# Setup rework of a two-layer hypergraph-conv kernel: W2 scaling, row sums, centring and transposes redistributed over the engines, with an earlier edge-weight load

A Trainium2 kernel in raw Bass, reviewed for correctness before it was run.

## The reference

~~~python
import numpy as np
import jax
import jax.numpy as jnp
def _softmax(x, axis=-1):
    return jax.nn.softmax(x, axis=axis)
def _gelu(x):
    return jax.nn.gelu(x, approximate=True)
def _silu(x):
    return jax.nn.silu(x)
def _sigmoid(x):
    return jax.nn.sigmoid(x)
def _layernorm(x, axis=-1, eps=1e-05):
    m = jnp.mean(x, axis=axis, keepdims=True)
    v = jnp.var(x, axis=axis, keepdims=True)
    return (x - m) / jnp.sqrt(v + eps)
def _scatter_add(tgt, idx, src, axis=0):
    return tgt.at[idx].add(src)
def _segment_sum(src, seg, n):
    return jax.ops.segment_sum(src, seg, n)
kernel_name = 'mk_adj_resnorm_d1_adj_r2_4248be'
def setup_inputs(seed: int=0):
    np.random.seed(seed)
    _w = jnp.asarray
    def _rec_inputs():
        import jax
        import jax.numpy as jnp
        _gk = jax.random.key(seed)
        x = 7.22e-05 + 1 * jax.random.normal(jax.random.fold_in(_gk, 1), (32, 256, 256), jnp.float32)
        _a = jax.random.bernoulli(jax.random.fold_in(_gk, 2), 0.0078125, (32, 256, 256))
        _a = jnp.logical_or(_a, jnp.swapaxes(_a, -1, -2))
        _a = jnp.logical_or(_a, jnp.eye(256, dtype=bool))
        _af = _a.astype(jnp.float32)
        _af = _af * jax.random.uniform(jax.random.fold_in(_gk, 3), (32, 256, 256), jnp.float32, 0.05, 1)
        adj = _af
        return (x, adj)
    x, adj = _rec_inputs()
    def _L0_gnn_setup():
        import jax, jax.numpy as jnp
        import numpy as np
        EPS_LN = 1e-05
        def hypergraph_conv(x, adj, W, b):
            N, C, _ = adj.shape
            H = (adj != 0).astype(x.dtype)
            w = adj.reshape(N, -1)[:, :C]
            xw = jnp.einsum('ncd,hd->nch', x, W)
            Dn = jnp.einsum('nce,ne->nc', H, w)
            Dn = jnp.where(Dn > 0, 1.0 / Dn, 0.0)
            Be = H.sum(axis=1)
            Be = jnp.where(Be > 0, 1.0 / Be, 0.0)
            m = Be[:, :, None] * jnp.einsum('nce,nch->neh', H, xw)
            out = Dn[:, :, None] * jnp.einsum('nce,neh->nch', H, m)
            return out + b
        def layer_norm(x, g, b):
            mu = jnp.mean(x, axis=-1, keepdims=True)
            var = jnp.var(x, axis=-1, keepdims=True)
            return (x - mu) * jax.lax.rsqrt(var + EPS_LN) * g + b
        key = jax.random.key(seed)
        ks = jax.random.split(key, 4)
        N, C, Din, Dh, Dout = (16, 512, 256, 512, 256)
        x = jax.random.normal(ks[0], (N, C, Din), dtype=jnp.float32)
        adj = jax.random.uniform(ks[1], (N, C, C), dtype=jnp.float32, minval=0.1, maxval=1.0)
        W1 = jax.random.normal(ks[2], (Dh, Din), dtype=jnp.float32) * (1.0 / np.sqrt(Din))
        b1 = jnp.zeros((Dh,), dtype=jnp.float32)
        gamma = jnp.ones((Dh,), dtype=jnp.float32)
        beta = jnp.zeros((Dh,), dtype=jnp.float32)
        W2 = jax.random.normal(ks[3], (Dout, Dh), dtype=jnp.float32) * (1.0 / np.sqrt(Dh))
        b2 = jnp.zeros((Dout,), dtype=jnp.float32)
        return {'x': x, 'adj': adj, 'W1': W1, 'b1': b1, 'gamma': gamma, 'beta': beta, 'W2': W2, 'b2': b2}
    _L0_gnn_all = _L0_gnn_setup()
    _L0_gnn_in = {k: v for k, v in _L0_gnn_all.items() if k in ('W1', 'b1', 'gamma', 'beta', 'W2', 'b2')}
    del _L0_gnn_all
    return {'x': x, 'adj': adj, 'L0_gnn_W1': _L0_gnn_in['W1'], 'L0_gnn_b1': _L0_gnn_in['b1'], 'L0_gnn_gamma': _L0_gnn_in['gamma'], 'L0_gnn_beta': _L0_gnn_in['beta'], 'L0_gnn_W2': _L0_gnn_in['W2'], 'L0_gnn_b2': _L0_gnn_in['b2']}
def reference(x, adj, L0_gnn_W1, L0_gnn_b1, L0_gnn_gamma, L0_gnn_beta, L0_gnn_W2, L0_gnn_b2):
    import jax
    import jax.numpy as jnp
    def _L0_gnn_ref(x, adj, W1, b1, gamma, beta, W2, b2):
        import jax, jax.numpy as jnp
        import numpy as np
        EPS_LN = 1e-05
        def hypergraph_conv(x, adj, W, b):
            N, C, _ = adj.shape
            H = (adj != 0).astype(x.dtype)
            w = adj.reshape(N, -1)[:, :C]
            xw = jnp.einsum('ncd,hd->nch', x, W)
            Dn = jnp.einsum('nce,ne->nc', H, w)
            Dn = jnp.where(Dn > 0, 1.0 / Dn, 0.0)
            Be = H.sum(axis=1)
            Be = jnp.where(Be > 0, 1.0 / Be, 0.0)
            m = Be[:, :, None] * jnp.einsum('nce,nch->neh', H, xw)
            out = Dn[:, :, None] * jnp.einsum('nce,neh->nch', H, m)
            return out + b
        def layer_norm(x, g, b):
            mu = jnp.mean(x, axis=-1, keepdims=True)
            var = jnp.var(x, axis=-1, keepdims=True)
            return (x - mu) * jax.lax.rsqrt(var + EPS_LN) * g + b
        h = jax.nn.relu(hypergraph_conv(x, adj, W1, b1))
        h = layer_norm(h, gamma, beta)
        y = hypergraph_conv(h, adj, W2, b2)
        return y + x
    x = _layernorm(x + _L0_gnn_ref(x, adj, L0_gnn_W1, L0_gnn_b1, L0_gnn_gamma, L0_gnn_beta, L0_gnn_W2, L0_gnn_b2), axis=-1)
    return x
_drawn_inputs = setup_inputs
def setup_inputs(seed=0):
    import zlib
    import numpy as np
    out = dict(_drawn_inputs(seed))
    spreads = {'L0_gnn_b1': (0.0, 0.1),
     'L0_gnn_gamma': (1.0, 0.2),
     'L0_gnn_beta': (0.0, 0.1),
     'L0_gnn_b2': (0.0, 0.1)}
    factors = {}
    for name, (base, spread) in spreads.items():
        noise = np.random.default_rng([zlib.crc32(name.encode()), seed]).standard_normal(out[name].shape)
        drawn = base * np.exp(spread * noise) if base else spread * noise
        out[name] = jnp.asarray(drawn.astype(out[name].dtype))
    for name, factor in factors.items():
        out[name] = (out[name] * factor).astype(out[name].dtype)
    return out
~~~

## The kernel before

This version passed the check below.

Parts that the change does not touch are left out, as marked.

~~~python
from contextlib import ExitStack
import concourse.bass as bass
from concourse import mybir
ALU = mybir.AluOpType
ACT = mybir.ActivationFunctionType
F32 = mybir.dt.float32
F32R = mybir.dt.float32r
BF16 = mybir.dt.bfloat16
AX_X = mybir.AxisListType.X
P = 128
EPS = 1e-5
TINY = 1.1754944e-38
SUMS = 32
def hypergraph_resnorm_kernel(nc, x, adj, W1, b1, gamma, beta, W2, b2, out):
    N, C, DI = x.shape
    DH = W1.shape[0]
    DO = W2.shape[0]
    CT, ET, DT, HT_, OT = C // P, C // P, DI // P, DH // P, DO // P
    assert C == 2 * P and DI == DO == 2 * P and DH == 4 * P and N % 2 == 0 and N >= 12
    x_rows = x.rearrange("n (p t) d -> n p t d", t=CT)
    adj_rows = adj.rearrange("n (p t) e -> n p t e", t=CT)
    out_rows = out.rearrange("n (p t) d -> n p t d", t=CT)
    with ExitStack() as ctx:
        def sb(name, shape, dt=F32):
            return ctx.enter_context(nc.sbuf_tensor(name, shape, dt))
        def bank(name, shape):
            return ctx.enter_context(nc.psum_tensor(name, shape, F32))
        def sem(name):
            return ctx.enter_context(nc.semaphore(name))
        ident = sb("ident", [P, P])
        ident_b = sb("ident_b", [P, P], BF16)
        ones = sb("ones", [P, P])
        eps = sb("eps", [P, 1])
        w1_in = sb("w1_in", [P, HT_, DI])
        w2_in = sb("w2_in", [P, OT, DH])
        gamma_all = sb("gamma_all", [P, DH])
        beta_all = sb("beta_all", [P, DH])
        wrow_in = sb("wrow_in", [N, C])
        b1_all = sb("b1_all", [P, DH])
        b2_all = sb("b2_all", [P, DO])
        edge_w = sb("edge_w", [P, ET, N, 2], F32R)
        w1_hi = sb("w1_hi", [P, DT, DH], F32R)
        w1_lo = sb("w1_lo", [P, DT, DH], F32R)
        w2_g = sb("w2_g", [P, OT, DH])
        w2_part = sb("w2_part", [P, OT, DH // SUMS])
        w2_mean = sb("w2_mean", [P, OT])
        w2_shift = sb("w2_shift", [P, OT])
        w2_c = sb("w2_c", [P, OT, DH])
        w2_b = sb("w2_b", [P, OT, DH])
        beta_col = sb("beta_col", [P, OT])
        beta_rep = sb("beta_rep", [P, OT, P])
        w2_hi = sb("w2_hi", [P, HT_, DO], F32R)
        w2_lo = sb("w2_lo", [P, HT_, DO], F32R)
        beta_w2 = sb("beta_w2", [P, DO])
        x_in = [sb(f"x_in{j}", [P, CT, DI]) for j in range(2)]
        adj_in = [sb(f"adj_in{j}", [P, CT, C]) for j in range(2)]
        res = [sb(f"res{j}", [P, CT, DO]) for j in range(2)]
        t_sb = [sb(f"t_sb{j}", [P, CT, DO]) for j in range(2)]
        out_sb = [sb(f"out_sb{j}", [P, CT, DO]) for j in range(2)]
        a_hi = [sb(f"a_hi{j}", [P, CT, C], F32R) for j in range(2)]
        a_lo = [sb(f"a_lo{j}", [P, CT, C], F32R) for j in range(2)]
        node_inv = [sb(f"node_inv{j}", [P, CT]) for j in range(2)]
        h = sb("h", [P, CT, C], BF16)
# ... lines 64 to 78 left out
        p_lo = sb("p_lo", [P, DT, C], F32R)
        v = sb("v", [P, CT, DH])
        r = sb("r", [P, CT, DH])
        st = sb("st", [P, 2 * CT, 6])
        mv = sb("mv", [P, 2 * CT, 2])
# ... lines 84 to 99 left out
        ts = ctx.enter_context(nc.psum_tensor("ts", [P, 1024], BF16))
# ... lines 101 to 111 left out
        beta_ps = qs[:, 0:DO]
        s_wrow = sem("s_edge_weights_loaded")
        s_w1 = sem("s_w1_loaded")
        s_w2 = sem("s_w2_loaded")
        s_gamma = sem("s_gamma_loaded")
        s_beta = sem("s_beta_loaded")
        s_b1 = sem("s_b1_loaded")
        s_b2 = sem("s_b2_loaded")
        s_zeroed = sem("s_zeroed")
        s_ones = sem("s_ones_made")
        s_const = sem("s_const_made")
        s_root = sem("s_root_taken")
        s_ewT = sem("s_edge_w_transposed")
        s_ewh = sem("s_edge_w_hi")
        s_ewl = sem("s_edge_w_lo")
        s_w1T = sem("s_w1_transposed")
        s_w1h = sem("s_w1_hi")
        s_w1l = sem("s_w1_lo")
        s_w2g = sem("s_w2_gamma")
        s_w2s = sem("s_w2_sums")
        s_w2c = sem("s_w2_centred")
        s_w2T = sem("s_w2_transposed")
        s_w2h = sem("s_w2_hi")
        s_w2l = sem("s_w2_lo")
        s_w2b = sem("s_w2_beta")
        s_bsum = sem("s_beta_sums")
        s_brep = sem("s_beta_rep")
        s_bT = sem("s_beta_w2_spread")
        s_bw2 = sem("s_beta_w2")
        x_loaded = [sem(f"x_loaded{j}") for j in range(2)]
        adj_loaded = [sem(f"adj_loaded{j}") for j in range(2)]
        out_stored = [sem(f"out_stored{j}") for j in range(2)]
        h_done = sem("h_done")
        edge_w_done = sem("edge_w_done")
        T_done = sem("T_done")
        A_tile = sem("A_tile")
        P_done = sem("P_done")
        Z_tile = sem("Z_tile")
# ... lines 150 to 189 left out
        def known(m, j):
            return not isinstance(m, int) or 0 <= 2 * m + j < N
        def ones_(m, j):
            return 2 * m + (j + 1)
# ... lines 194 to 197 left out
        def wait(eng, s, value):
            if not isinstance(value, int) or value > 0:
                eng.wait_ge(s, value)
        def run(eng, slot, setup=None, ahead=2):
            slot(-1, 0)
            if setup:
# ... lines 204 to 212 left out
            for m in range(whole, N // 2):
                slot(m, 0)
                slot(m, 1)
            slot(N // 2, 0)
            slot(N // 2, 1)
        block = ctx.enter_context(nc.Block())
        @block.sync
        def _(sp):
            def load_x(m, j):
                if known(m, j):
                    sp.dma_start(x_in[j % 2][:, :, :], x_rows[2 * m + j]).then_inc(x_loaded[j % 2], 16)
            def load_adj(m, j):
                if known(m, j):
                    sp.dma_start(adj_in[j % 2][:, :, :], adj_rows[2 * m + j]).then_inc(adj_loaded[j % 2], 16)
            def rows(a):
                return a.rearrange("(a d) -> a d", a=1).broadcast_to([P, a.shape[0]])
            load_adj(0, 0)
            load_x(0, 0)
            sp.dma_start(w1_in[:, :, :], W1.rearrange("(k p) d -> p k d", p=P)).then_inc(s_w1, 16)
            sp.dma_start(wrow_in[:, :], adj[:, 0, :]).then_inc(s_wrow, 16)
            sp.dma_start(w2_in[:, :, :], W2.rearrange("(k p) h -> p k h", p=P)).then_inc(s_w2, 16)
            sp.dma_start(gamma_all[:, :], rows(gamma)).then_inc(s_gamma, 16)
            load_adj(0, 1)
            sp.dma_start(b2_all[:, :], rows(b2)).then_inc(s_b2, 16)
            sp.dma_start(b1_all[:, :], rows(b1)).then_inc(s_b1, 16)
            sp.dma_start(beta_all[:, :], rows(beta)).then_inc(s_beta, 16)
            load_x(0, 1)
            def slot(m, j):
                if known(m, j + 4) and known(m, j + 2):
                    wait(sp, h_done, ones_(m, j + 2))
                    load_adj(m, j + 4)
                if known(m, j + 3) and known(m, j + 1):
                    wait(sp, x_hi_done, ones_(m, j + 1))
                    wait(sp, x_lo_done, ones_(m, j + 1))
                    wait(sp, x2_done, ones_(m, j + 1))
                    load_x(m, j + 3)
                if known(m, j - 2):
                    wait(sp, out_tile, tiles(m, j - 2, 1))
                    sp.dma_start(out_rows[2 * m + (j - 2)], out_sb[j % 2][:, :, :]) \
                      .then_inc(out_stored[j % 2], 16)
            run(sp, slot, ahead=4)
            sp.wait_ge(out_stored[0], 16 * (N // 2))
            sp.wait_ge(out_stored[1], 16 * (N // 2))
        @block.tensor
        def _(pe):
# ... lines 258 to 279 left out
            def aggregate_x(m, j):
# ... lines 281 to 286 left out
                for k in range(DT):
                    at = slice(k * P, (k + 1) * P)
                    for t in range(CT):
                        for xx in (x_hi, x_lo):
                            pe.matmul(p_ps[:, k, :], xx[:, t, at], a_hi[n][:, t, :],
                                      start=(t == 0 and xx is x_hi), stop=False)
                    for t in range(CT):
                        if k == 0 and t == 1:
                            wait(pe, a_lo_tile, tiles(m, j, 1))
                        ins = pe.matmul(p_ps[:, k, :], x_hi[:, t, at], a_lo[n][:, t, :], start=False,
                                        stop=(t == CT - 1))
                ins.then_inc(P_done, 1)
            def hidden(m, j):
                wait(pe, p_hi_done, ones_(m, j))
                wait(pe, r_lo_tile, tiles(m, j - 1, 1))
                for t in range(CT):
                    at = slice(t * P, (t + 1) * P)
                    for k in range(DT):
                        for w in (w1_hi, w1_lo):
                            pe.matmul(z_ps[t][:, :], p_hi[:, k, at], w[:, k, :],
                                      start=(k == 0 and w is w1_hi), stop=False)
                    if t == 0:
                        wait(pe, p_lo_done, ones_(m, j))
# ... lines 310 to 313 left out
            def transpose_r(m, j):
                wait(pe, v_tile, tiles(m, j, 1))
                for t in range(CT):
                    wait(pe, r_tile, tiles(m, j, t))
                    for k in range(HT_):
                        ins = pe.transpose(r_ps[k // 2][:, k % 2, t * P:(t + 1) * P],
                                           r[:, t, k * P:(k + 1) * P], ident[:, :])
                        if t == CT - 1 and k % 2:
                            ins.then_inc(R_half, 1)
            def project(m, j, t):
                wait(pe, y_tile, tiles(m, j - 1, t))
                at = slice(t * P, (t + 1) * P)
                for k in range(HT_):
                    if t == 0 and k % 2 == 0:
                        wait(pe, r_hi_tile, tiles(m, j, k // 2))
                    for w in (w2_hi, w2_lo):
                        pe.matmul(y_ps[t], r_hi[:, k, at], w[:, k, :],
                                  start=(k == 0 and w is w2_hi), stop=False)
                for k in range(HT_):
                    if t == 0 and k % 2 == 0:
                        wait(pe, r_lo_tile, tiles(m, j, k // 2))
                    ins = pe.matmul(y_ps[t], r_lo[:, k, at], w2_hi[:, k, :], start=False,
                                    stop=(k == HT_ - 1))
                ins.then_inc(Y_tile, 1)
            def aggregate_y(m, j):
# ... lines 339 to 341 left out
                for t in range(CT):
                    at = slice(t * P, (t + 1) * P)
                    for k in range(CT):
                        for a in (a_hi, a_lo):
                            pe.matmul(q_ps[:, t, :], a[n][:, k, at], y_hi[:, k, :],
                                      start=(k == 0 and a is a_hi), stop=False)
                    if t == 0:
                        wait(pe, y_lo_tile, tiles(m, j, 1))
# ... lines 350 to 353 left out
            def setup():
                pe.wait_ge(s_wrow, 16)
                for k in range(ET):
                    ins = pe.transpose(wcol_ps[:, k, :], wrow_in[:, k * P:(k + 1) * P], ident[0:N, 0:N])
                ins.then_inc(s_ewT, 1)
                pe.wait_ge(s_w1, 16)
# ... lines 360 to 364 left out
                pe.wait_ge(s_ewl, 1)
            def setup_w2():
                pe.wait_ge(s_w2c, OT)
                for k in range(HT_):
                    for o in range(OT):
                        ins = pe.transpose(w2_ps[k // 2][:, k % 2, o * P:(o + 1) * P],
                                           w2_c[:, o, k * P:(k + 1) * P], ident[:, :])
                    if k % 2:
                        ins.then_inc(s_w2T, 1)
            def setup_beta():
                pe.wait_ge(s_brep, OT)
                for o in range(OT):
                    ins = pe.transpose(beta_ps[:, o * P:(o + 1) * P], beta_rep[:, o, :], ident[:, :])
                ins.then_inc(s_bT, 1)
            def slot(m, j):
                if known(m, j):
                    if isinstance(m, int) and 2 * m + j == 0:
                        pe.wait_ge(s_w1h, DT)
                        pe.wait_ge(s_w1l, DT)
                    hidden(m, j)
                if known(m, j - 1):
                    if isinstance(m, int) and 2 * m + j == 1:
                        pe.wait_ge(s_bw2, 1)
                    aggregate_y(m, j - 1)
                if known(m, j + 1):
                    build_a(m, j + 1)
                if known(m, j):
                    transpose_r(m, j)
                if known(m, j + 2):
                    transpose_h(m, j + 2)
                if known(m, j + 1):
                    aggregate_x(m, j + 1)
                if isinstance(m, int) and 2 * m + j == -1:
                    setup_w2()
                if isinstance(m, int) and 2 * m + j == 0:
                    pe.wait_ge(s_w2h, 2)
                    pe.wait_ge(s_w2l, 2)
                if known(m, j):
                    project(m, j, 0)
                if isinstance(m, int) and 2 * m + j == 0:
                    setup_beta()
                if known(m, j):
                    project(m, j, 1)
            pe.wait_ge(s_const, 3)
            run(pe, slot, setup)
        @block.vector
        def _(dve):
            def setup():
                dve.wait_ge(s_ewT, 1)
                dve.tensor_copy(edge_w[:, :, :, 0], wcol_ps).then_inc(s_ewh, 1)
                dve.wait_ge(s_ewh, 1)
                dve.tensor_tensor(edge_w[:, :, :, 1], wcol_ps, edge_w[:, :, :, 0].bitcast(F32),
                                  ALU.subtract).then_inc(s_ewl, 1)
                for d in range(DT):
                    dve.wait_ge(s_w1h, d + 1)
                    dve.tensor_tensor(w1_lo[:, d, :], w1_ps[d][:, :], w1_hi[:, d, :].bitcast(F32),
                                      ALU.subtract).then_inc(s_w1l, 1)
            def setup_w2_rows():
                dve.wait_ge(s_w2, 16)
                dve.wait_ge(s_gamma, 16)
                for o in range(OT):
                    dve.tensor_tensor(w2_g[:, o, :], w2_in[:, o, :], gamma_all[:, :],
                                      ALU.mult).then_inc(s_w2g, 1)
            def setup_w2_centre():
                dve.wait_ge(s_w2g, OT)
                dve.tensor_reduce(w2_part[:, :, :], w2_g[:, :, :].rearrange("p o (a b) -> p o a b", b=SUMS),
                                  AX_X, ALU.add).then_inc(s_w2s, 1)
                dve.wait_ge(s_w2s, 1)
                dve.tensor_reduce(w2_mean[:, :], w2_part[:, :, :], AX_X, ALU.add).then_inc(s_w2s, 1)
                dve.wait_ge(s_w2s, 2)
                dve.tensor_scalar(w2_shift[:, :], w2_mean[:, :], -1.0 / DH, None, ALU.mult).then_inc(s_w2s, 1)
                dve.wait_ge(s_w2s, 3)
                for o in range(OT):
                    dve.tensor_scalar(w2_c[:, o, :], w2_g[:, o, :], w2_shift[:, o:o + 1], None,
                                      ALU.add).then_inc(s_w2c, 1)
            def setup_w2():
                for k in range(2):
                    dve.wait_ge(s_w2h, k + 1)
                    dve.tensor_tensor(w2_lo[:, 2 * k:2 * k + 2, :], w2_ps[k],
                                      w2_hi[:, 2 * k:2 * k + 2, :].bitcast(F32),
                                      ALU.subtract).then_inc(s_w2l, 1)
            def setup_beta_row():
                dve.wait_ge(s_bT, 1)
                dve.tensor_copy(beta_w2[:, :], beta_ps).then_inc(s_bw2, 1)
            def conv1_out(m, j, t):
                if t == 0:
                    wait(dve, node_inv_done, ones_(m, j))
                    wait(dve, R_half, tiles(m, j - 1, 1))
                    if isinstance(m, int) and 2 * m + j == 0:
                        dve.wait_ge(s_b1, 16)
                wait(dve, r_tile, tiles(m, j - 1, t))
                wait(dve, Z_tile, tiles(m, j, t))
                dve.scalar_tensor_tensor(v[:, t, :], z_ps[t][:, :], node_inv[j % 2][:, t:t + 1],
                                         b1_all[:, :], ALU.mult, ALU.add).then_inc(v_tile, 1)
            def stats1(m, j, t):
                wait(dve, r_tile, tiles(m, j, t))
# ... lines 461 to 486 left out
            def newton1(m, j):
# ... lines 488 to 490 left out
                dve.scalar_tensor_tensor(newton_a[:, a:b], mv[:, a:b, 1], EPS, sd_inv[:, a:b],
                                         ALU.add, ALU.mult).then_inc(newton_a_done, 1)
            def newton2(m, j):
                a, b = columns(m, j)
                wait(dve, newton_a_done, ones_(m, j))
                wait(dve, rstd_done, ones_(m, j - 1))
                dve.scalar_tensor_tensor(newton_b[:, a:b], newton_a[:, a:b], -0.5, sd_inv[:, a:b],
                                         ALU.mult, ALU.mult).then_inc(newton_b_done, 1)
            def newton3(m, j):
                a, b = columns(m, j)
# ... lines 501 to 504 left out
                dve.scalar_tensor_tensor(rstd[:, a:b], newton_b[:, a:b], 1.5, sd_inv[:, a:b],
                                         ALU.add, ALU.mult).then_inc(rstd_done, 1)
            def shifts(m, j):
                wait(dve, rstd_done, ones_(m, j))
                wait(dve, out_tile, tiles(m, j - 3, 1))
                dve.scalar_tensor_tensor(shift[:, :], mv[:, CT:, 0], -1.0, rstd[:, CT:],
                                         ALU.mult, ALU.mult).then_inc(shift_done, 1)
            def conv2_out(m, j, t):
                if t == 0:
# ... lines 514 to 516 left out
                dve.scalar_tensor_tensor(t_sb[j % 2][:, t, :], q_ps[:, t, :], node_inv[j % 2][:, t:t + 1],
                                         res[j % 2][:, t, :], ALU.mult, ALU.add).then_inc(t_tile, 1)
            def split_r(m, j, k):
                wait(dve, r_hi_tile, tiles(m, j, k))
# ... lines 521 to 529 left out
            def project_out(m, j, t):
                if t == 0:
                    wait(dve, rstd_done, ones_(m, j))
                if isinstance(m, int) and 2 * m + j == 0:
                    dve.wait_ge(s_bw2, 1)
                wait(dve, Y_tile, tiles(m, j, t))
                wait(dve, y_lo_tile, tiles(m, j - 1, t))
                wait(dve, y_hi_tile, tiles(m, j - 1, t))
                dve.scalar_tensor_tensor(y[:, t, :], y_ps[t], rstd[:, t:t + 1], beta_w2[:, :],
                                         ALU.mult, ALU.add).then_inc(y_tile, 1)
            def node_weight(m, j, t):
                wait(dve, a_hi_tile, tiles(m, j, t))
                wait(dve, node_inv_done, ones_(m, j - 1))
                dve.tensor_reduce(node_w[:, t:t + 1], d_ps[:, t, :], AX_X, ALU.add).then_inc(node_w_tile, 1)
            def node_guard(m, j):
                wait(dve, node_w_tile, tiles(m, j, 1))
                dve.tensor_scalar(node_w1[:, :], node_w[:, :], TINY, None, ALU.max).then_inc(node_w1_done, 1)
            def node_recip(m, j):
                wait(dve, node_w1_done, ones_(m, j))
                dve.reciprocal(node_r[:, :], node_w1[:, :]).then_inc(node_r_done, 1)
            def node_inverse(m, j):
                wait(dve, node_r_done, ones_(m, j))
                wait(dve, t_tile, tiles(m, j - 2, 1))
                dve.scalar_tensor_tensor(node_inv[j % 2][:, :], node_w[:, :], 0.0, node_r[:, :],
                                         ALU.is_gt, ALU.mult).then_inc(node_inv_done, 1)
            def incidence(m, j):
                wait(dve, adj_loaded[j % 2], loads(m, j))
                wait(dve, T_done, ones_(m, j - 1))
                dve.tensor_scalar(h[:, :, :], adj_in[j % 2][:, :, :], 0.0, None,
                                  ALU.not_equal).then_inc(h_done, 1)
            def edge_weight(m, j):
                if isinstance(m, int) and 2 * m + j == 0:
                    dve.wait_ge(s_ewl, 1)
                wait(dve, A_tile, tiles(m, j - 1, 1))
                if isinstance(m, int):
                    w = edge_w[:, :, 2 * m + j, :]
                else:
                    w = edge_w[:, :, bass.ds(2 * m + j, 1), :].rearrange("p k n h -> p k (n h)")
                dve.tensor_scalar(hb_hi[:, :, C:C + 2], w.bitcast(F32), 1.0, None, ALU.mult) \
                   .then_inc(edge_w_done, 1)
            def edge_guard(m, j):
                wait(dve, ht_tile, tiles(m, j, 1))
                dve.tensor_scalar(edge_n1[:, :], edge_n[:, :], 1.0, None, ALU.max).then_inc(edge_n1_done, 1)
            def edge_recip(m, j):
                wait(dve, edge_n1_done, ones_(m, j))
                dve.reciprocal(edge_inv[:, :], edge_n1[:, :]).then_inc(edge_inv_done, 1)
            def edge_split(m, j):
                wait(dve, edge_inv_done, ones_(m, j))
                dve.tensor_tensor(edge_inv_hi[:, :], edge_inv[:, :], ones[:, 0:ET],
                                   ALU.mult).then_inc(edge_hi_done, 1)
                wait(dve, edge_hi_done, ones_(m, j))
                dve.tensor_tensor(edge_inv_lo[:, :], edge_inv[:, :], edge_inv_hi[:, :].bitcast(F32),
                                   ALU.subtract).then_inc(edge_lo_done, 1)
            def hb_low(m, j):
                wait(dve, edge_lo_done, ones_(m, j))
                wait(dve, A_tile, tiles(m, j - 1, 1))
                dve.tensor_tensor(hb_lo[:, :, :], ht[:, :, :].bitcast(F32),
                                   edge_inv_lo[:, :].unsqueeze(2).broadcast_to([P, ET, C]),
                                   ALU.mult).then_inc(hb_lo_done, 1)
            def split_p(m, j):
                wait(dve, p_hi_done, ones_(m, j))
                wait(dve, Z_tile, tiles(m, j - 1, 1))
                dve.tensor_tensor(p_lo[:, :, :], p_ps, p_hi[:, :, :].bitcast(F32),
                                  ALU.subtract).then_inc(p_lo_done, 1)
            def slot(m, j):
                i = 2 * m + j if isinstance(m, int) else None
                rows = known(m, j) or known(m, j - 2)
                k = 2 * m + j - N + 1 if i else 0
                if known(m, j + 1):
                    edge_weight(m, j + 1)
                if known(m, j + 2):
                    incidence(m, j + 2)
                if i == -1:
                    setup_w2_rows()
                if known(m, j):
                    conv1_out(m, j, 0)
                    conv1_out(m, j, 1)
                    stats1(m, j, 0)
                    stats1(m, j, 1)
                if known(m, j + 1):
                    split_a(m, j + 1, 0)
                    node_weight(m, j + 1, 0)
                    split_a(m, j + 1, 1)
                    node_weight(m, j + 1, 1)
                if i == -1:
                    setup_w2_centre()
                if rows:
                    before_means(m, j)
                last = known(m, j - 1) and not known(m, j)
                if known(m, j - 1) and not last:
                    conv2_out(m, j - 1, 0)
                elif rows:
                    dve.memset(spare[:, k:k + 1], 0.0)
                if rows:
                    means(m, j)
                if known(m, j):
                    split_r(m, j, 0)
                if rows:
                    invert(m, j)
                if known(m, j):
                    split_r(m, j, 1)
                if rows:
                    newton1(m, j)
                if known(m, j - 1) and not last:
                    conv2_out(m, j - 1, 1)
                if rows:
                    newton2(m, j)
                if known(m, j + 2):
                    edge_guard(m, j + 2)
                if known(m, j + 1):
                    node_guard(m, j + 1)
                if rows:
                    newton3(m, j)
                if known(m, j + 2):
                    edge_recip(m, j + 2)
                if i == -2:
                    edge_split(m, j + 2)
                    hb_low(m, j + 2)
                if known(m, j + 1):
                    node_recip(m, j + 1)
                if i == 0:
                    setup_beta_row()
                if known(m, j):
                    project_out(m, j, 0)
                if known(m, j + 1):
                    split_p(m, j + 1)
                if known(m, j):
                    project_out(m, j, 1)
                if known(m, j - 2):
                    shifts(m, j)
                if known(m, j + 1):
                    node_inverse(m, j + 1)
                if i == -1:
                    setup_w2()
                if last:
                    conv2_out(m, j - 1, 0)
                    conv2_out(m, j - 1, 1)
                if known(m, j - 1):
                    stats2(m, j - 1, 0)
                    stats2(m, j - 1, 1)
            run(dve, slot, setup)
        @block.scalar
        def _(act):
            def setup():
                for d in range(DT):
                    act.wait_ge(s_w1T, d + 1)
                    act.copy(w1_hi[:, d, :], w1_ps[d][:, :]).then_inc(s_w1h, 1)
            def setup_w2():
                for k in range(2):
                    act.wait_ge(s_w2T, k + 1)
                    act.copy(w2_hi[:, 2 * k:2 * k + 2, :], w2_ps[k]).then_inc(s_w2h, 1)
            def setup_beta():
                act.wait_ge(s_w2b, OT)
                for o in range(OT):
                    act.activation(w2_b[:, o, :], w2_b[:, o, :], ACT.Copy,
                                   accum_out=beta_col[:, o:o + 1]).then_inc(s_bsum, 1)
            def incidence(m, j, k):
                if k == 0:
                    wait(act, T_done, ones_(m, j))
                    wait(act, A_tile, tiles(m, j - 1, 1))
                    wait(act, hb_lo_done, ones_(m, j - 1))
                    wait(act, hb_hi_done, ones_(m, j - 1))
                    wait(act, edge_n1_done, ones_(m, j - 1))
                act.activation(ht[:, k, :], t_ps[:, k, :], ACT.Copy,
                               accum_out=edge_n[:, k:k + 1]).then_inc(ht_tile, 1)
            def y_high(m, j, t):
                wait(act, y_tile, tiles(m, j, t))
# ... lines 697 to 729 left out
                wait(act, P_done, ones_(m, j - 1))
                act.copy(x_hi[:, :, :], x_in[j % 2][:, :, :]).then_inc(x_hi_done, 1)
            def double(m, j):
                wait(act, x_loaded[j % 2], loads(m, j))
                wait(act, res_done, ones_(m, j - 1))
                act.activation(x2[:, :, :], x_in[j % 2][:, :, :], ACT.Copy, scale=2.0).then_inc(x2_done, 1)
            def slot(m, j):
                if known(m, j):
                    relu(m, j, 0)
                i = 2 * m + j if isinstance(m, int) else None
                if known(m, j + 1) and i != -1:
                    x_high(m, j + 1)
                if known(m, j):
                    relu(m, j, 1)
                if known(m, j + 1):
                    a_high(m, j + 1, 0)
                    a_high(m, j + 1, 1)
                if known(m, j):
                    r_high(m, j, 0)
                    r_high(m, j, 1)
                if known(m, j) or known(m, j - 2):
                    deviations(m, j)
                if known(m, j + 2):
                    incidence(m, j + 2, 0)
                    incidence(m, j + 2, 1)
                if known(m, j + 1):
                    p_high(m, j + 1)
                if i == -2:
                    x_high(m, j + 2)
                if i == -1:
                    setup_w2()
                    setup_beta()
                if known(m, j + 1):
                    double(m, j + 1)
                if known(m, j):
                    y_high(m, j, 0)
                    y_high(m, j, 1)
                if known(m, j - 2):
                    normalise(m, j - 2, 0)
                    normalise(m, j - 2, 1)
            act.wait_ge(s_const, 3)
            act.activation(sd[:, :], ones[:, 0:2 * CT], ACT.Sqrt, bias=eps[:, 0:1]).then_inc(s_root, 1)
            act.wait_ge(s_root, 1)
            run(act, slot, setup)
        @block.gpsimd
        def _(pool):
            def setup_beta():
                pool.wait_ge(s_w2, 16)
                pool.wait_ge(s_beta, 16)
                for o in range(OT):
                    pool.tensor_tensor(w2_b[:, o, :], w2_in[:, o, :], beta_all[:, :],
                                       ALU.mult).then_inc(s_w2b, 1)
            def setup_beta_rep():
                pool.wait_ge(s_bsum, 2)
                for o in range(OT):
                    pool.tensor_scalar(beta_rep[:, o, :], ones[:, :], beta_col[:, o:o + 1], 1.0,
                                       ALU.mult, ALU.mult).then_inc(s_brep, 1)
            def y_low(m, j, t):
                wait(pool, y_hi_tile, tiles(m, j, t))
                wait(pool, y_tile, tiles(m, j, t))
                wait(pool, Q_done, ones_(m, j - 1))
                pool.tensor_tensor(y_lo[:, t, :], y[:, t, :], y_hi[:, t, :].bitcast(F32),
                                   ALU.subtract).then_inc(y_lo_tile, 1)
            def hb_high(m, j):
                wait(pool, edge_inv_done, ones_(m, j))
                wait(pool, ht_tile, tiles(m, j, 1))
                wait(pool, A_tile, tiles(m, j - 1, 1))
                pool.tensor_tensor(hb_hi[:, :, 0:C], ht[:, :, :].bitcast(F32),
                                   edge_inv[:, :].unsqueeze(2).broadcast_to([P, ET, C]),
                                   ALU.mult).then_inc(hb_hi_done, 1)
            def edge_split(m, j):
                wait(pool, edge_inv_done, ones_(m, j))
                pool.tensor_tensor(edge_inv_hi[:, :], edge_inv[:, :], ones[:, 0:ET],
                                   ALU.mult).then_inc(edge_hi_done, 1)
                wait(pool, edge_hi_done, ones_(m, j))
                pool.tensor_tensor(edge_inv_lo[:, :], edge_inv[:, :], edge_inv_hi[:, :].bitcast(F32),
                                   ALU.subtract).then_inc(edge_lo_done, 1)
            def hb_low(m, j):
                wait(pool, edge_lo_done, ones_(m, j))
                wait(pool, A_tile, tiles(m, j - 1, 1))
                pool.tensor_tensor(hb_lo[:, :, :], ht[:, :, :].bitcast(F32),
                                   edge_inv_lo[:, :].unsqueeze(2).broadcast_to([P, ET, C]),
                                   ALU.mult).then_inc(hb_lo_done, 1)
            def x_low(m, j):
                wait(pool, x_hi_done, ones_(m, j))
                wait(pool, x_loaded[j % 2], loads(m, j))
                wait(pool, P_done, ones_(m, j - 1))
                pool.tensor_tensor(x_lo[:, :, :], x_in[j % 2][:, :, :], x_hi[:, :, :].bitcast(F32),
                                   ALU.subtract).then_inc(x_lo_done, 1)
            def residual(m, j):
                if isinstance(m, int) and 2 * m + j == 0:
                    pool.wait_ge(s_b2, 16)
                wait(pool, x2_done, ones_(m, j))
                wait(pool, t_tile, tiles(m, j - 2, 1))
                pool.tensor_tensor(res[j % 2][:, :, :], x2[:, :, :],
                                   b2_all[:, :].unsqueeze(1).broadcast_to([P, CT, DO]),
                                   ALU.add).then_inc(res_done, 1)
            def slot(m, j):
                i = 2 * m + j if isinstance(m, int) else None
                if known(m, j + 1) and i != -1:
                    hb_low(m, j + 1)
                    x_low(m, j + 1)
                if i == -1:
                    setup_beta()
                if i == 0:
                    setup_beta_rep()
                if known(m, j):
                    residual(m, j)
                if known(m, j + 2):
                    hb_high(m, j + 2)
                if i == -2:
                    x_low(m, j + 2)
                elif known(m, j + 2):
                    edge_split(m, j + 2)
                if known(m, j):
                    y_low(m, j, 0)
                    y_low(m, j, 1)
            pool.memset(ident[:, :], 0.0).then_inc(s_zeroed, 1)
            pool.memset(ones[:, :], 1.0).then_inc(s_ones, 1)
            pool.wait_ge(s_zeroed, 1)
            pool.affine_select(out=ident[:, :], in_=ident[:, :], compare_op=ALU.not_equal, fill=1.0,
# ... lines 851 to 856 left out
_INS = ["x", "adj", "L0_gnn_W1", "L0_gnn_b1", "L0_gnn_gamma", "L0_gnn_beta", "L0_gnn_W2", "L0_gnn_b2"]
def kernel(**inputs):
# ... lines 859 to 864 left out
    for name in _INS:
        a = _np.ascontiguousarray(inputs[name])
        arrays[f"in_{name}_dram"] = a
        args.append(nc.dram_tensor(f"in_{name}_dram", a.shape, _mybir.dt.from_np(a.dtype),
                                   kind="ExternalInput").ap())
    shape = arrays["in_x_dram"].shape
    args.append(nc.dram_tensor("out_0_dram", shape, _mybir.dt.from_np(_np.dtype("float32")),
# ... lines 872 to 876 left out
~~~

## The change

The change shortens the kernel's prologue. The gamma scaling of W2 moves from VectorE to GpSimd, and the row sums become two ScalarE copies with an accumulator output. The transposes of the centred W2, with their hi and lo splits, move from slot -1 into slot 0 behind the first `hidden`. The edge-weight row is loaded earlier, and its first copy into `hb_hi` happens inside VectorE's setup, so the first `build_a` can start sooner.

~~~diff
--- before.py
+++ after.py
@@ -9,9 +9,8 @@
 AX_X = mybir.AxisListType.X
 P = 128
 EPS = 1e-5
 TINY = 1.1754944e-38
-SUMS = 32
 def hypergraph_resnorm_kernel(nc, x, adj, W1, b1, gamma, beta, W2, b2, out):
     N, C, DI = x.shape
     DH = W1.shape[0]
     DO = W2.shape[0]
@@ -41,10 +40,10 @@
         edge_w = sb("edge_w", [P, ET, N, 2], F32R)
         w1_hi = sb("w1_hi", [P, DT, DH], F32R)
         w1_lo = sb("w1_lo", [P, DT, DH], F32R)
         w2_g = sb("w2_g", [P, OT, DH])
-        w2_part = sb("w2_part", [P, OT, DH // SUMS])
-        w2_mean = sb("w2_mean", [P, OT])
+        w2_sum = sb("w2_sum", [P, OT])
+        w2_spare = sb("w2_spare", [P, DH])
         w2_shift = sb("w2_shift", [P, OT])
         w2_c = sb("w2_c", [P, OT, DH])
         w2_b = sb("w2_b", [P, OT, DH])
         beta_col = sb("beta_col", [P, OT])
@@ -128,8 +127,9 @@
         s_w1h = sem("s_w1_hi")
         s_w1l = sem("s_w1_lo")
         s_w2g = sem("s_w2_gamma")
         s_w2s = sem("s_w2_sums")
+        s_w2m = sem("s_w2_means")
         s_w2c = sem("s_w2_centred")
         s_w2T = sem("s_w2_transposed")
         s_w2h = sem("s_w2_hi")
         s_w2l = sem("s_w2_lo")
@@ -226,11 +226,11 @@
                     sp.dma_start(adj_in[j % 2][:, :, :], adj_rows[2 * m + j]).then_inc(adj_loaded[j % 2], 16)
             def rows(a):
                 return a.rearrange("(a d) -> a d", a=1).broadcast_to([P, a.shape[0]])
             load_adj(0, 0)
+            sp.dma_start(wrow_in[:, :], adj[:, 0, :]).then_inc(s_wrow, 16)
             load_x(0, 0)
             sp.dma_start(w1_in[:, :, :], W1.rearrange("(k p) d -> p k d", p=P)).then_inc(s_w1, 16)
-            sp.dma_start(wrow_in[:, :], adj[:, 0, :]).then_inc(s_wrow, 16)
             sp.dma_start(w2_in[:, :, :], W2.rearrange("(k p) h -> p k h", p=P)).then_inc(s_w2, 16)
             sp.dma_start(gamma_all[:, :], rows(gamma)).then_inc(s_gamma, 16)
             load_adj(0, 1)
             sp.dma_start(b2_all[:, :], rows(b2)).then_inc(s_b2, 16)
@@ -381,8 +381,10 @@
                     if isinstance(m, int) and 2 * m + j == 0:
                         pe.wait_ge(s_w1h, DT)
                         pe.wait_ge(s_w1l, DT)
                     hidden(m, j)
+                if isinstance(m, int) and 2 * m + j == 0:
+                    setup_w2()
                 if known(m, j - 1):
                     if isinstance(m, int) and 2 * m + j == 1:
                         pe.wait_ge(s_bw2, 1)
                     aggregate_y(m, j - 1)
@@ -393,10 +395,8 @@
                 if known(m, j + 2):
                     transpose_h(m, j + 2)
                 if known(m, j + 1):
                     aggregate_x(m, j + 1)
-                if isinstance(m, int) and 2 * m + j == -1:
-                    setup_w2()
                 if isinstance(m, int) and 2 * m + j == 0:
                     pe.wait_ge(s_w2h, 2)
                     pe.wait_ge(s_w2l, 2)
                 if known(m, j):
@@ -414,27 +414,17 @@
                 dve.tensor_copy(edge_w[:, :, :, 0], wcol_ps).then_inc(s_ewh, 1)
                 dve.wait_ge(s_ewh, 1)
                 dve.tensor_tensor(edge_w[:, :, :, 1], wcol_ps, edge_w[:, :, :, 0].bitcast(F32),
                                   ALU.subtract).then_inc(s_ewl, 1)
+                edge_weight(0, 0)
                 for d in range(DT):
                     dve.wait_ge(s_w1h, d + 1)
                     dve.tensor_tensor(w1_lo[:, d, :], w1_ps[d][:, :], w1_hi[:, d, :].bitcast(F32),
                                       ALU.subtract).then_inc(s_w1l, 1)
-            def setup_w2_rows():
-                dve.wait_ge(s_w2, 16)
-                dve.wait_ge(s_gamma, 16)
-                for o in range(OT):
-                    dve.tensor_tensor(w2_g[:, o, :], w2_in[:, o, :], gamma_all[:, :],
-                                      ALU.mult).then_inc(s_w2g, 1)
             def setup_w2_centre():
-                dve.wait_ge(s_w2g, OT)
-                dve.tensor_reduce(w2_part[:, :, :], w2_g[:, :, :].rearrange("p o (a b) -> p o a b", b=SUMS),
-                                  AX_X, ALU.add).then_inc(s_w2s, 1)
-                dve.wait_ge(s_w2s, 1)
-                dve.tensor_reduce(w2_mean[:, :], w2_part[:, :, :], AX_X, ALU.add).then_inc(s_w2s, 1)
-                dve.wait_ge(s_w2s, 2)
-                dve.tensor_scalar(w2_shift[:, :], w2_mean[:, :], -1.0 / DH, None, ALU.mult).then_inc(s_w2s, 1)
-                dve.wait_ge(s_w2s, 3)
+                dve.wait_ge(s_w2s, OT)
+                dve.tensor_scalar(w2_shift[:, :], w2_sum[:, :], -1.0 / DH, None, ALU.mult).then_inc(s_w2m, 1)
+                dve.wait_ge(s_w2m, 1)
                 for o in range(OT):
                     dve.tensor_scalar(w2_c[:, o, :], w2_g[:, o, :], w2_shift[:, o:o + 1], None,
                                       ALU.add).then_inc(s_w2c, 1)
             def setup_w2():
@@ -594,26 +584,25 @@
             def slot(m, j):
                 i = 2 * m + j if isinstance(m, int) else None
                 rows = known(m, j) or known(m, j - 2)
                 k = 2 * m + j - N + 1 if i else 0
-                if known(m, j + 1):
+                if known(m, j + 1) and i != -1:
                     edge_weight(m, j + 1)
                 if known(m, j + 2):
                     incidence(m, j + 2)
-                if i == -1:
-                    setup_w2_rows()
                 if known(m, j):
                     conv1_out(m, j, 0)
                     conv1_out(m, j, 1)
+                if i == 0:
+                    setup_w2()
+                if known(m, j):
                     stats1(m, j, 0)
                     stats1(m, j, 1)
                 if known(m, j + 1):
                     split_a(m, j + 1, 0)
                     node_weight(m, j + 1, 0)
                     split_a(m, j + 1, 1)
                     node_weight(m, j + 1, 1)
-                if i == -1:
-                    setup_w2_centre()
                 if rows:
                     before_means(m, j)
                 last = known(m, j - 1) and not known(m, j)
                 if known(m, j - 1) and not last:
@@ -646,8 +635,10 @@
                     edge_split(m, j + 2)
                     hb_low(m, j + 2)
                 if known(m, j + 1):
                     node_recip(m, j + 1)
+                if i == -1:
+                    setup_w2_centre()
                 if i == 0:
                     setup_beta_row()
                 if known(m, j):
                     project_out(m, j, 0)
@@ -658,10 +649,8 @@
                 if known(m, j - 2):
                     shifts(m, j)
                 if known(m, j + 1):
                     node_inverse(m, j + 1)
-                if i == -1:
-                    setup_w2()
                 if last:
                     conv2_out(m, j - 1, 0)
                     conv2_out(m, j - 1, 1)
                 if known(m, j - 1):
@@ -673,8 +662,14 @@
             def setup():
                 for d in range(DT):
                     act.wait_ge(s_w1T, d + 1)
                     act.copy(w1_hi[:, d, :], w1_ps[d][:, :]).then_inc(s_w1h, 1)
+            def setup_w2_rows():
+                act.wait_ge(s_w2g, OT)
+                for o in range(OT):
+                    act.activation(w2_spare[:, :], w2_g[:, o, :], ACT.Copy,
+                                   accum_out=w2_sum[:, o:o + 1]).then_inc(s_w2s, 1)
+                    act.wait_ge(s_w2s, o + 1)
             def setup_w2():
                 for k in range(2):
                     act.wait_ge(s_w2T, k + 1)
                     act.copy(w2_hi[:, 2 * k:2 * k + 2, :], w2_ps[k]).then_inc(s_w2h, 1)
@@ -743,22 +738,25 @@
                     relu(m, j, 1)
                 if known(m, j + 1):
                     a_high(m, j + 1, 0)
                     a_high(m, j + 1, 1)
+                if i == 0:
+                    setup_w2()
                 if known(m, j):
                     r_high(m, j, 0)
                     r_high(m, j, 1)
                 if known(m, j) or known(m, j - 2):
                     deviations(m, j)
                 if known(m, j + 2):
                     incidence(m, j + 2, 0)
                     incidence(m, j + 2, 1)
+                if i == -1:
+                    setup_w2_rows()
                 if known(m, j + 1):
                     p_high(m, j + 1)
                 if i == -2:
                     x_high(m, j + 2)
                 if i == -1:
-                    setup_w2()
                     setup_beta()
                 if known(m, j + 1):
                     double(m, j + 1)
                 if known(m, j):
@@ -772,10 +770,15 @@
             act.wait_ge(s_root, 1)
             run(act, slot, setup)
         @block.gpsimd
         def _(pool):
+            def setup_w2():
+                pool.wait_ge(s_w2, 16)
+                pool.wait_ge(s_gamma, 16)
+                for o in range(OT):
+                    pool.tensor_tensor(w2_g[:, o, :], w2_in[:, o, :], gamma_all[:, :],
+                                       ALU.mult).then_inc(s_w2g, 1)
             def setup_beta():
-                pool.wait_ge(s_w2, 16)
                 pool.wait_ge(s_beta, 16)
                 for o in range(OT):
                     pool.tensor_tensor(w2_b[:, o, :], w2_in[:, o, :], beta_all[:, :],
                                        ALU.mult).then_inc(s_w2b, 1)
@@ -829,8 +832,9 @@
                 if known(m, j + 1) and i != -1:
                     hb_low(m, j + 1)
                     x_low(m, j + 1)
                 if i == -1:
+                    setup_w2()
                     setup_beta()
                 if i == 0:
                     setup_beta_rep()
                 if known(m, j):
~~~

## The check

The check is the build for the chip, then a run in the instruction-level simulator with its race detector on. The run must end, and the outputs must be finite and agree with the reference within bounds. The ways it can end:

A. it passes
B. a data race: two accesses to the same memory (SBUF, PSUM or DRAM) that nothing orders, a PSUM bank conflict among them
C. a semaphore race: a wait that different increments can meet, or an increment or clear that is not ordered with a wait and can change what the wait sees
D. deadlock or hang: instructions wait on each other for ever, whether the build finds the cycle, the simulator stops, or the run times out
E. NaN or inf turns up in an output or on the way
F. wrong values: finite, but they differ from the reference by more than the check allows
G. a read of memory that was never written or still holds another tile's data, or an access out of bounds
H. the build refuses the kernel: no space, an operand or instruction that the hardware rules do not allow, or a check of the builder such as low-precision accumulation
I. the chip stops the program with an error

## The review, before the run

Slots are numbered i = 2m+j. The prologue runs i = -2, the setup functions, i = -1, then i = 0.

**W2 PSUM banks (least trusted).** The definition of `w2_ps` is among the left-out lines, so its banks must be inferred.
- PE now writes `w2_ps` after `hidden(0)` and before `build_a(1)`. ScalarE reads it after `a_high(1, 1)`, and VectorE reads it after `conv1_out(0, 1)`.
- Before `pe.wait_ge(s_w2l, 2)`, PE also runs `build_a(1)`, `transpose_r(0)`, `transpose_h(2)` and `aggregate_x(1)`. `w2_ps` must therefore avoid the banks of A, Z/R and T.
- Z is excluded because the old `hidden(0)` followed the old transposes with no wait on their readers. P is excluded because the old transposes could precede `split_p(0)`.
- The A banks are not strictly excluded. In the old order `edge_w_done` for item 1 came after VectorE's `setup_w2`, which would have protected them silently; that protection is now gone.
- Elsewhere the code guards bank reuse explicitly: `s_bw2` before `aggregate_y(0)`, and `r_lo_tile` before `hidden`. For W2 the only guard stands before `project(0, 0)`. That fits the Y and Q banks, whose next writers, `project(0, 0)` and `setup_beta`, both follow the waits on `s_w2h` and `s_w2l`.

Within W2, VectorE waits `s_w2h` k+1 before reading bank k, so ScalarE and VectorE never share a bank.

**Deadlock, slot -1.**
- Pool `setup_w2` needs only the `s_w2` and `s_gamma` loads, which SP issues unconditionally.
- ScalarE `setup_w2_rows` waits `s_w2g` = 2 and stands before `p_high(0)`.
- VectorE `setup_w2_centre` waits `s_w2s` = 2 and stands before `split_p(0)`.
- `incidence(1)` on ScalarE precedes the new wait, so `edge_guard(1)` on VectorE is fed. The chain runs one way.

**Deadlock, slot 0.**
- VectorE stops at `setup_w2` until ScalarE passes `a_high(1, 1)`, which needs `build_a(1)`.
- `build_a(1)` needs `edge_w_done` = 2, the first VectorE instruction of the slot. It also needs `hb_hi` from Pool slot -1 and `hb_lo` from the start of Pool slot 0.
- None of the visible inputs depends on VectorE work after `setup_w2`. `relu(0, ·)` needs only `conv1_out`, which comes earlier. No cycle found.

**Semaphore counts.**
- `s_w2g`: two increments, Pool only; ScalarE waits 2.
- `s_w2s`: two increments, ScalarE only; its own waits are 1 and 2, and VectorE waits 2.
- `s_w2m`: one increment, one wait. `s_w2c`: two increments, PE waits 2.
- `s_w2T`, `s_w2h` and `s_w2l`: two each, as before. No semaphore has two incrementing engines.

**SBUF ordering.**
- `w2_g` is written by Pool. VectorE reads it after `s_w2s`, which ScalarE raises only after waiting `s_w2g`. The old code already relied on this kind of transitive order: `split_p` waits `p_hi_done`, not `P_done`.
- `w2_spare` is written twice, separated by `act.wait_ge(s_w2s, o + 1)`.
- `setup_beta` dropped its `s_w2` wait, but Pool's `setup_w2` runs directly before it and has already waited.

**Edge weight.** `edge_weight(0, 0)` waits `s_ewl` itself. Its `A_tile` wait targets the item before item 0, as the old call from slot -1 did, and should be skipped as non-positive. `i != -1` removes exactly that old call, so `edge_w_done` still counts once per item. It writes columns `C:C + 2`, disjoint from Pool's `0:C`. The helper is defined before `run(dve, slot, setup)` executes.

**Initialisation, space and operands.** `accum_out` into an unwritten column matches `beta_col` and `edge_n`, which already passed. `w2_spare` adds 2 KiB per partition; the visible buffers total well under the 208 KiB limit. The new Pool multiply has the form `setup_beta` already used.

**Numerics.** One 512-element fp32 sum replaces the 32-wide partial sums. A sum error near 1e-6 gives a mean error near 2e-9. Multiplied by a normalised row sum of a few hundred, that stays below 1e-6.

**Unrolling.** `i == 0` is a Python-level slot, as the old `setup_beta_row` already needed.

Chances: A 0.84, B 0.06, C 0.01, D 0.03, E 0.01, F 0.03, G 0.01, H 0.01, I 0.00.

Forecast: A.

## The result

The version passed the check.

## Which parts matter

Each of these was run through the same check:

- the change without its part at lines 230 to 398 (from `load_x(0, 0)`) of the kernel before: passed the check

## Why

**What the runs decide.** The full version passed, so every conflict the detector looks for was absent in its run. A second version also passed. It kept the old code in lines 230 to 398: the old place of the `wrow_in` load, and the W2 transposes on PE at the end of slot -1. Neither of those two moves is needed to pass the check.

**The banks of W2.** The reduced version is the harder case for `w2_ps`.
- PE transposes in slot -1, but ScalarE copies only in slot 0 after `a_high(m, j + 1, 1)`. VectorE subtracts only after `conv1_out(m, j, 1)`.
- The transposed data therefore lies unread while PE runs `hidden` for item 0 and `build_a` for item 1. Nothing visible makes `transpose_r`, `transpose_h` and the first matmuls of `aggregate_x` in slot 0 wait for the W2 readers either. The rest of `aggregate_x` does stand behind them: `wait(pe, a_lo_tile, tiles(m, j, 1))` needs `split_a` for item 1, which follows `setup_w2` on VectorE.
- A clean run there means that none of the writes of `hidden`, `build_a`, `transpose_r` and `transpose_h` before that wait touches the W2 data. In the full version the transposes come after `hidden`, so the data waits for less.
- The next possible writers, `project` and `setup_beta`, stand behind `pe.wait_ge(s_w2h, 2)` and `pe.wait_ge(s_w2l, 2)`. Moving `project` above those waits would lose this explicit order. What would be left is the order implied by `a_lo_tile` in `aggregate_x` and `r_hi_tile` in `project`, which VectorE and ScalarE raise after their `setup_w2` (not run).

**ScalarE and VectorE on one bank.** `dve.wait_ge(s_w2h, k + 1)` holds the VectorE read of half k until ScalarE has finished copying it. Waiting for `k` instead would let the two meet (not run).

**The chain over three engines in slot -1.** Pool writes `w2_g` and raises `s_w2g`. ScalarE waits `s_w2g` at OT, fills `w2_sum` and raises `s_w2s`. VectorE waits `s_w2s` at OT, and its wait on `s_w2m` covers `w2_shift`. VectorE reads `w2_g` without waiting on `s_w2g`, which is sound because ScalarE's increments come after that wait.

The order in the streams keeps this free of a cycle. On VectorE, `edge_guard` and `edge_recip` for item 1 precede `setup_w2_centre`. On ScalarE, `incidence` for item 1 precedes `setup_w2_rows`. On Pool, `setup_w2` precedes `hb_high` and waits only on loads.

**VectorE in slot 0.** `setup_w2` stands after both `conv1_out` calls and before `stats1`. ScalarE reaches its own `setup_w2` only after `relu` and `a_high`. Had VectorE's call stood before `conv1_out`, VectorE would wait for ScalarE, while `relu`, if it reads `v` as its place suggests, would wait for VectorE (not run; `relu` is left out).

**The edge weight.** `edge_weight(0, 0)` in the setup and `i != -1` in the slot belong together. Without the second, `edge_w_done` would reach 2 on item 0 alone, and a per-item wait for item 1 could pass early (not run; the wait in `build_a` is left out).

**Pool's dropped wait.** `setup_beta` no longer waits `s_w2`. It is covered because `setup_w2` on the same engine waits it just before. Swapping the two calls would remove that cover (not run).

**Numbers.** The row sums are now one fp32 accumulation each, and the outputs stayed within bounds. The size of the error is not shown.

**Not settled.** The definitions of `w2_ps`, `build_a`, `a_high` and `relu` are left out, so the bank layout is inferred from the two passes. No run isolates the engine moves, the new sums or the early edge weight.

## On a chip

The Trainium skill's PSUM page says that two engines in one bank and quadrant at once raise an error on the chip and can return wrong data. The two simulator passes speak against such an overlap, but the chip's own timing was not run. That the shift of work between engines makes the prologue shorter rests on nothing shown.

## The review in hindsight

The forecast was right. The deciding step was the inference on `w2_ps`: Z was excluded because "the old `hidden(0)` followed the old transposes with no wait on their readers", and the Y and Q banks were shown to sit behind the waits on `s_w2h` and `s_w2l`.

The review left one doubt open, "The A banks are not strictly excluded". Both runs answer it, because in each `build_a` for item 1 ran between the transposes and their readers.

One sentence is too wide: "No semaphore has two incrementing engines." It holds for the seven semaphores listed just before it. Over the whole kernel it does not: `edge_hi_done`, `edge_lo_done` and `hb_lo_done` are raised by VectorE at `i == -2` and by Pool later. The change does not touch those, so the forecast is unaffected.

## What to carry to other kernels

When setup work moves to a later slot, list every write that now falls between the producer and the last reader of its PSUM banks, and find the wait that guards the next reuse. When a call is taken out of a loop and made earlier, check that the loop skips exactly that one call, so that the semaphore still counts once per item. When a wait is dropped, find the earlier wait on the same engine that covers it, and make sure that the order of the two calls is fixed.
